# A change to a kernel

A Trainium2 kernel in Tile. Each change is traced through the code before it is run; then its result is given, and at the end why.

## The inputs

The reference program's inputs, by name, type and shape:

~~~text
x: float32 [32, 256, 256]
ctx_1024: float32 [32, 256, 256]
mask_1x1xSxS2_ik0: int32 [1, 1, 256, 256]
L0_attn_Wqa: float32 [256, 64]
L0_attn_Wqb: float32 [64, 256]
L0_attn_Wkva: float32 [256, 32]
L0_attn_Wkvb: float32 [32, 128]
L0_attn_Wout: float32 [256, 256]
L0_attn_bout: float32 [256]
L0_xattn_wq: float32 [256, 256]
L0_xattn_bq: float32 [256]
L0_xattn_wk: float32 [256, 256]
L0_xattn_bk: float32 [256]
L0_xattn_wv: float32 [256, 256]
L0_xattn_bv: float32 [256]
L0_xattn_wo: float32 [256, 256]
L0_xattn_bo: float32 [256]
L0_ffn_w1: float32 [1024, 256]
L0_ffn_b1: float32 [1024]
L0_ffn_w2: float32 [256, 1024]
L0_ffn_b2: float32 [256]
~~~

## The kernel

This version passes the check below.

~~~python
from contextlib import ExitStack
import numpy as np
import concourse.bass as bass
import concourse.tile as tile
from concourse import mybir
from concourse.masks import make_identity
from concourse._compat import with_exitstack
F32 = mybir.dt.float32
F32R = mybir.dt.float32r
BF16 = mybir.dt.bfloat16
F16 = mybir.dt.float16
F8 = mybir.dt.float8e4
I32 = mybir.dt.int32
AF = mybir.ActivationFunctionType
ALU = mybir.AluOpType
AX = mybir.AxisListType
PSUM = bass.MemoryType.PSUM
B, S, E = 32, 256, 256
H, KVH, D = 16, 4, 16
QL, KVL, FF = 64, 32, 1024
P = 128
G = 4
HB = 32
TOK = 2 * S
NI = B * S // TOK
NT = TOK // P
EC = E // P
FC = FF // P
SCALE = D ** -0.5
NEG_CAUSAL = -1.0e30
NEG_MASK = -float(2 ** 32)
HIGHEST = 3.0e38
NO_CAP = float(2 ** 100)
EPS = 1e-5
@with_exitstack
def decoder_layer(
    ctx: ExitStack,
    tc: tile.TileContext,
    x, ctxT, mask,
    w_a, w_q, w_k, w_v, w_out, b_out,
    x_wq, x_bq, x_wk, x_bk, x_wv, x_bv, x_wo, x_bo,
    f_w1, f_b1, f_w2, f_b2,
    cossin, ones2, low, sel,
    out,
):
    nc = tc.nc
    const = ctx.enter_context(tc.tile_pool(name="const", bufs=1))
    act = ctx.enter_context(tc.tile_pool(name="act", bufs=2))
    sm = ctx.enter_context(tc.tile_pool(name="sm", bufs=2))
    p_sc = ctx.enter_context(tc.tile_pool(name="p_sc", bufs=3, space=PSUM))
    p_mm = ctx.enter_context(tc.tile_pool(name="p_mm", bufs=2, space=PSUM))
    def mm_bank(name):
        return p_mm.tile([P, 512], F32, tag="mm", name=name)
    def two_banks(name):
        return p_sc.tile([P, 2, 512], F32, tag="sc", name=name)
    def fetch(t, src):
        nc.sync.dma_start(out=t, in_=src)
        return t
    def load(name, src):
        return fetch(const.tile(list(src.shape), src.dtype, name=name), src)
    def load_x(i):
        xt = act.tile([P, NT, E], F32, tag="x", name=f"x_{i}", bufs=5)
        return fetch(xt, x[i * TOK : (i + 1) * TOK, :].rearrange("(t p) e -> p t e", p=P))
    def load_ctx(i):
        ct = act.tile([P, EC, TOK], F32, tag="ctxT", name=f"ctxT_{i}", bufs=1)
        return fetch(ct, ctxT[:, i * TOK : (i + 1) * TOK].rearrange("(c p) t -> p c t", p=P))
    half = const.tile([P, NT], F32, name="half")
    nc.vector.memset(half, -0.5)
    ident = const.tile([P, P], F32, name="ident")
    make_identity(nc, ident)
    ident_r = const.tile([P, P], F32R, name="ident_r")
    nc.vector.tensor_copy(ident_r, ident)
    mask_t = act.tile([P, 2, 2, S], F32, tag="x", name="mask_t", bufs=5)
    first = load_x(0)
    wa_sb = load("wa_sb", w_a)
    bout_sb = load("bout_sb", b_out)
    wk_f = fetch(sm.tile([P, 2, E], F32, tag="hl", name="wk_f", bufs=3), w_k)
    wq_f = fetch(sm.tile([P, 2, E], F32, tag="hl", name="wq_f", bufs=3), w_q)
    cs_sb = load("cs_sb", cossin)
    wv_f = fetch(sm.tile([P, KVH * D], F32, tag="ms", name="wv_f"), w_v)
    low_sb = load("low_sb", low)
    ones2_f = fetch(sm.tile([P, P], F32, tag="nmT", name="ones2_f"), ones2)
    sel_f = fetch(act.tile([4 * H, 4, P], F32, tag="oT", name="sel_f"), sel)
    wk_s = const.tile([P, 2, E], F32R, name="wk_s")
    wq_s = [const.tile([P, 2, E], F32R, name=f"wq_{h}") for h in "hl"]
    wv_s = const.tile([P, KVH * D], F32R, name="wv_s")
    ones2_sb = const.tile([P, P], F32R, name="ones2_sb")
    sel_sb = const.tile([4 * H, 4, P], F32R, name="sel_sb")
    causal_qk = const.tile([P, S], BF16, name="causal_qk")
    mb_qk = const.tile([P, 2, S], BF16, name="mb_qk")
    cap_kq = const.tile([P, 2, S], BF16, name="cap_kq")
    keep = const.tile([P, S], BF16, name="keep")
    w2_q = const.tile([P, FC, E], F8, name="w2_q")
    b2_q = const.tile([P, E], F16, name="b2_q")
    def latent_weights():
        nc.scalar.copy(wq_s[0], wq_f)
        nc.gpsimd.tensor_tensor(wq_s[1], wq_f, wq_s[0].bitcast(F32), ALU.subtract)
        for w, f in ((wk_s, wk_f), (wv_s, wv_f)):
            hi = sm.tile(list(f.shape), F32R, tag="t", name="hi_w")
            nc.scalar.copy(hi, f)
            nc.vector.scalar_tensor_tensor(w, hi.bitcast(F32), low_sb, f, ALU.mult, ALU.add)
    def score_constants():
        nc.vector.tensor_copy(ones2_sb, ones2_f)
        nc.gpsimd.tensor_copy(sel_sb, sel_f)
        tri_f = sm.tile([P, S], F32, tag="t", name="tri_f")
        nc.gpsimd.memset(tri_f, 0.0)
        nc.gpsimd.affine_select(
            out=tri_f, in_=tri_f, compare_op=ALU.is_ge, fill=NEG_CAUSAL,
            base=P, pattern=[[-1, S]], channel_multiplier=1,
        )
        nc.vector.tensor_copy(causal_qk, tri_f)
    def striped(name, shape, n, column):
        tiles = []
        for i in range(n):
            t = const.tile(shape, F32, name=f"{name}_{i}")
            nc.gpsimd.memset(t, 0.0)
            if column is not None:
                nc.gpsimd.memset(t[:, :, :, column : column + 1], 1.0)
            tiles.append(t)
        return tiles
    maxima = [t.bitcast(F32R) for t in striped("maxima", [P, 2, 4, HB], 2, None)]
    v_self = striped("v_self", [P, NT, KVH, HB], 1, 1)[0]
    v_cross = striped("v_cross", [P, NT, H, HB], 1, 1)[0]
    mask_sb = mask_t[:, 0].bitcast(I32)
    w2_f = [
        act.tile([P, FC // 2, E], F32, tag=tag, name=f"w2_f{h}", bufs=1)
        for h, tag in enumerate(("hq", "xnF"))
    ]
    b2_f = sm.tile([P, E], F32, tag="y16", name="b2_f", bufs=1)
    later = {}
    for name, src in (
        ("xwk", x_wk), ("xbk", x_bk), ("xwv", x_wv), ("xbv", x_bv), ("wout", w_out),
        ("xwq", x_wq), ("xbq", x_bq), ("xwo", x_wo), ("xbo", x_bo), ("w1", f_w1), ("b1", f_b1),
    ):
        later[name] = (const.tile(list(src.shape), src.dtype, name=f"{name}_sb"), src)
    xwk_sb, xbk_sb, xwv_sb, xbv_sb, wout_sb, xwq_sb, xbq_sb, xwo_sb, xbo_sb, w1_sb, b1_sb = (
        t for t, _ in later.values()
    )
    def fetch_later(*names):
        for n in names:
            fetch(*later[n])
    def fetch_mask():
        fetch(mask_sb, mask.rearrange("(c p) k -> p c k", p=P))
    def fetch_w2(h):
        fetch(w2_f[h], f_w2[:, h * FC // 2 : (h + 1) * FC // 2, :])
        if h == 1:
            fetch(b2_f, f_b2)
    def cross_mask():
        masked = mask_t[:, 1]
        nc.vector.tensor_scalar(masked, mask_sb, 0.0, None, ALU.is_equal)
        allm = const.tile([P, 2], F32, name="allm")
        nc.vector.tensor_reduce(allm, masked, AX.X, ALU.min)
        keep_c = const.tile([P, 2], F32, name="keep_c")
        nc.vector.tensor_scalar(keep_c, allm, -1.0, 1.0, ALU.mult, ALU.add)
        keep_t = act.tile([P, 3, P], F32, tag="oT", name="keep_t")
        nc.vector.memset(keep_t[:, 2], 1.0)
        for c in range(2):
            nc.vector.tensor_scalar(
                masked[:, c, :], masked[:, c, :], keep_c[:, c : c + 1], NEG_MASK,
                ALU.mult, ALU.mult,
            )
            nc.vector.tensor_scalar(
                keep_t[:, c], keep_t[:, 2], keep_c[:, c : c + 1], None, ALU.mult
            )
        nc.vector.tensor_copy(mb_qk, masked)
        return masked, keep_t
    def cross_mask_rows(masked):
        ps = mm_bank("ps_mb")
        for kc in range(2):
            for qc in range(2):
                nc.tensor.transpose(
                    ps[:, kc * S + qc * P : kc * S + (qc + 1) * P],
                    masked[:, qc, kc * P : (kc + 1) * P], ident,
                )
        nc.vector.tensor_scalar(
            cap_kq.rearrange("p c q -> p (c q)"), ps, NO_CAP / -NEG_MASK, NO_CAP, ALU.mult, ALU.add
        )
    def kept_rows(keep_t):
        ps = mm_bank("ps_keep")
        for c in range(2):
            nc.tensor.matmul(
                ps[:, c * P : (c + 1) * P], keep_t[:, c], ident, start=True, stop=True
            )
        nc.vector.tensor_copy(keep, ps[:, :S])
    def values_bias():
        rows = act.tile([P, 3, P], F32, tag="oT", name="bias_rows")
        nc.vector.memset(rows[:, 2], 1.0)
        ps = mm_bank("ps_bias")
        for c in range(EC):
            nc.vector.tensor_scalar(rows[:, c], rows[:, 2], xbv_sb[:, c : c + 1], None, ALU.mult)
            nc.tensor.matmul(
                ps[:, :E], rows[:, c], xwo_sb[:, c, :], start=(c == 0), stop=(c == EC - 1)
            )
        nc.vector.tensor_tensor(xbo_sb, ps[:, :E], xbo_sb, ALU.add)
    def quantized(h):
        nc.vector.tensor_copy(
            w2_q[:, h * FC // 2 : (h + 1) * FC // 2, :], w2_f[h], saturate=False
        )
        if h == 1:
            nc.vector.tensor_copy(b2_q, b2_f)
    class Norm:
        def __init__(self, xin, name):
            self.x, self.name = xin, name
            self.stats = sm.tile([P, NT, 6], F32, tag="stats", name=f"stats_{name}")
            self.mv = sm.tile([P, NT, 2], F32, tag="mv", name=f"mv_{name}")
            self.ve = sm.tile([P, NT], F32, tag="ve", name=f"ve_{name}")
            self.rstd = sm.tile([P, NT], F32, tag="rstd", name=f"rstd_{name}")
            self.shift = sm.tile([P, NT], F32, tag="shift", name=f"shift_{name}")
            self.xn = act.tile([P, NT, E], F32, tag="xn", name=f"xn_{name}", bufs=1)
        def moments(self, t2):
            two = slice(2 * t2, 2 * t2 + 2)
            for t in range(2 * t2, 2 * t2 + 2):
                nc.vector.bn_stats(self.stats[:, t, :], self.x[:, t, :])
                nc.vector.bn_aggr(self.mv[:, t, :], self.stats[:, t, :])
            nc.gpsimd.tensor_scalar(self.ve[:, two], self.mv[:, two, 1], EPS, None, ALU.add)
            nc.gpsimd.tensor_tensor(self.rstd[:, two], self.ve[:, two], half[:, two], ALU.pow)
            nc.gpsimd.tensor_scalar(self.ve[:, two], self.mv[:, two, 0], -1.0, None, ALU.mult)
            nc.gpsimd.tensor_tensor(self.shift[:, two], self.ve[:, two], self.rstd[:, two], ALU.mult)
        def scaled(self, t2, row):
            two = slice(2 * t2, 2 * t2 + 2)
            for t in range(2 * t2, 2 * t2 + 2):
                nc.scalar.activation(
                    self.xn[:, t, :], self.x[:, t, :], AF.Identity,
                    bias=self.shift[:, t : t + 1], scale=self.rstd[:, t : t + 1],
                )
            if row is not None:
                nc.gpsimd.tensor_tensor(
                    self.x[:, two, :], self.x[:, two, :],
                    row.unsqueeze(1).to_broadcast([P, 2, E]), ALU.add,
                )
    def transposed(xn, xnT, c, name):
        ps = mm_bank(f"ps_T_{name}_{c}")
        for t in range(NT):
            nc.tensor.transpose(ps[:, t * P : (t + 1) * P], xn[:, t, c * P : (c + 1) * P], ident)
        nc.scalar.copy(xnT[:, c, :], ps)
    def spread(job, t, part, e):
        queue = nc.scalar if job.first and e == 1 else nc.sync
        queue.dma_start(out=t, in_=part[e * 64 : (e + 1) * 64])
    def queries(job, c, hl):
        for e in range(2):
            g = 2 * c + e
            t = act.tile([P, TOK], F32R, tag=f"q{g}{job.set}", name=f"q{g}_{job.name}", bufs=1)
            rows = t.bitcast(F32).rearrange("(r s) t -> s r t", s=2)
            for s in range(2):
                spread(job, rows[s], hl[:, s, :].bitcast(F32), e)
            job.q[g] = t
    def keys(job, c, hl):
        for e in range(2):
            g = 2 * c + e
            t = act.tile([P, 2, TOK], F32R, tag=f"k{g}{job.set}", name=f"k{g}_{job.name}", bufs=1)
            rows = t.bitcast(F32).rearrange("(r s) h t -> s r h t", s=2)
            for s in range(2):
                spread(job, rows[s], hl.bitcast(F32), e)
            job.k[g] = [t[:, h, :] for h in range(2)]
    def halves(name):
        return sm.tile([P, 2, TOK], F32R, tag="hl", name=f"hl_{name}", bufs=3)
    def split(name, r, n=P):
        hl = halves(name)
        nc.scalar.copy(hl[:n, 0, :], r[:n])
        nc.gpsimd.tensor_tensor(hl[:n, 1, :], r[:n], hl[:n, 0, :].bitcast(F32), ALU.subtract)
        return hl
    def rope(name, parts, a, b, r):
        ps = mm_bank(f"ps_r_{name}")
        for m in range(2):
            for n, w in enumerate(parts):
                nc.tensor.matmul(
                    ps[:, m * S : (m + 1) * S], w[:, m, :], a[:, b * S : (b + 1) * S],
                    start=(n == 0), stop=(n == len(parts) - 1),
                )
        t = sm.tile([P, 2, S], F32, tag="t", name=f"t_{name}")
        nc.vector.tensor_tensor(t, ps.rearrange("p (m s) -> p m s", m=2), cs_sb, ALU.mult)
        nc.gpsimd.tensor_tensor(r[:, b * S : (b + 1) * S], t[:, 0, :], t[:, 1, :], ALU.add)
    def dense_pair(ps, t2, lhs, w, chunks):
        for t in range(2):
            for c in range(chunks):
                o = (2 * t2 + t) * P
                nc.tensor.matmul(
                    ps[:, t * E : (t + 1) * E], lhs[:, c, o : o + P], w[:, c, :],
                    start=(c == 0), stop=(c == chunks - 1),
                )
    class Job:
        def __init__(self, name, n, causal):
            self.name, self.set, self.causal, self.first = name, n % 2, causal, n == 0
            self.q, self.k = {}, {}
            self.num = {}
            self.mx, self.nmT, self.wT = {}, {}, {}
    units = [(g, b) for g in range(G) for b in range(2)]
    turn = [0]
    def row_max(job, u):
        g, b = units[u]
        mx = maxima[turn[0] % len(maxima)]
        turn[0] += 1
        pts = [two_banks(f"s1_{job.name}_{u}_{hp}") for hp in range(2)]
        for c in range(2):
            w = (c + 1) * P if job.causal else S
            for n, k_ in enumerate(job.k[g]):
                for j in range(4):
                    r = j * HB
                    nc.tensor.matmul(
                        pts[j // 2][:, j % 2, c * S : c * S + w],
                        job.q[g][r : r + HB, b * S + c * P : b * S + (c + 1) * P],
                        k_[r : r + HB, b * S : b * S + w],
                        start=(c == 0 and n == 0), stop=(c == 1 and n == 1),
                    )
        m = sm.tile([P, 2, 4], F32, tag="m", name=f"m_{job.name}_{u}")
        for j in range(4):
            for c in range(2):
                w = (c + 1) * P if job.causal else S
                ms = sm.tile([P, S], F32, tag="ms", name=f"ms_{job.name}_{u}_{j}_{c}")
                nc.vector.tensor_tensor_reduce(
                    ms[:, :w], pts[j // 2][:, j % 2, c * S : c * S + w],
                    causal_qk[:, S - w :] if job.causal else mb_qk[:, c, :],
                    -1.0, HIGHEST, ALU.add, ALU.min, m[:, c, j : j + 1],
                )
        nc.gpsimd.tensor_copy(mx[:, :, :, 0], m)
        nc.gpsimd.tensor_tensor(
            mx[:, :, :, 1], m, mx.bitcast(F32)[:, :, :, 0], ALU.subtract
        )
        job.mx[u] = mx
    def max_rows(job, u):
        mx = job.mx.pop(u)
        ps = mm_bank(f"ps_max_{job.name}_{u}")
        for c in range(2):
            nc.tensor.matmul(
                ps[:, c * P : (c + 1) * P], mx[:, c].rearrange("p j r -> p (j r)"), ident_r,
                start=True, stop=True,
            )
        nmT = sm.tile([P, S], F32R, tag="nmT", name=f"nmT_{job.name}_{u}")
        nc.scalar.copy(nmT, ps[:, :S])
        job.nmT[u] = nmT
    waiting = []
    def catch_up():
        cap = cap_kq.rearrange("p c q -> p (c q)").unsqueeze(1).to_broadcast([P, 2, 2 * S])
        while waiting:
            wT = waiting.pop(0)
            nc.vector.tensor_tensor(wT, wT, cap, ALU.min)
    def weigh(job, u):
        g, b = units[u]
        nmT = job.nmT.pop(u)
        pts = [two_banks(f"s2_{job.name}_{u}_{hp}") for hp in range(2)]
        for c in range(2):
            q0 = c * P if job.causal else 0
            kc = slice(b * S + c * P, b * S + (c + 1) * P)
            for n in range(3):
                for j in range(4):
                    r = j * HB
                    nc.tensor.matmul(
                        pts[j // 2][:, j % 2, c * S : c * S + S - q0],
                        job.k[g][n][r : r + HB, kc] if n < 2 else ones2_sb[r : r + HB, :],
                        job.q[g][r : r + HB, b * S + q0 : (b + 1) * S]
                        if n < 2 else nmT[r : r + HB, q0:S],
                        start=(c == 0 and n == 0), stop=(c == 1 and n == 2),
                    )
        job.wT[u] = pts
    def exponential(job, u, hp):
        n = S + P if job.causal else 2 * S
        for pt in [job.wT[u][hp]]:
            wT = sm.tile([P, 2, 2 * S], F32, tag=f"wT{hp}", name=f"wT_{job.name}_{u}_{hp}", bufs=3)
            nc.scalar.activation(wT[:, :, :n], pt[:, :, :n], AF.Exp, scale=SCALE)
            if job.causal:
                for jj in range(2):
                    o = wT[:, jj, :].rearrange("p (c x) -> p c x", c=4)[:, ::2, :]
                    nc.gpsimd.affine_select(
                        out=o, in_=o, compare_op=ALU.is_ge, fill=0.0, base=0,
                        pattern=[[0, 2], [1, P]], channel_multiplier=-1,
                    )
            else:
                waiting.append(wT)
            job.wT[u][hp] = wT
    def values(job, u):
        g, b = units[u]
        av = mm_bank(f"av_{job.name}_{u}")
        wTs = job.wT.pop(u)
        for c in range(2):
            q0 = c * P if job.causal else 0
            for j in range(4):
                head = g if job.causal else 4 * g + j
                nc.tensor.matmul(
                    av[j * HB : (j + 1) * HB, q0:S],
                    job.v[:, 2 * b + c, head, :],
                    wTs[j // 2][:, j % 2, c * S : c * S + S - q0],
                    start=(c == 0), stop=(c == 1),
                )
        if b == 0:
            job.num[g] = sm.tile([P, TOK], F32, tag="num", name=f"num_{job.name}_{g}")
        nc.scalar.copy(job.num[g][:, b * S : (b + 1) * S], av[:, :S])
        if b == 1:
            gather(job, g, job.num.pop(g))
    def gather(job, g, num):
        if g == 0:
            job.oT = act.tile([P, EC, TOK], F32, tag="oT", name=f"oT_{job.name}")
            job.den = sm.tile([2 * H, S], F32, tag="den", name=f"den_{job.name}", bufs=1)
        for b in range(2):
            nc.sync.dma_start(
                out=job.den[b * H + 4 * g : b * H + 4 * g + 4, :],
                in_=num[1::HB, b * S : (b + 1) * S],
            )
        nc.sync.dma_start(
            out=job.oT[g % 2 * 64 : g % 2 * 64 + 64, g // 2, :],
            in_=num.rearrange("(r s) t -> s r t", s=2)[0],
        )
    def invert(job):
        job.rec_f = sm.tile([2 * H, S], F32, tag="rec", name=f"rec_{job.name}", bufs=1)
        nc.vector.reciprocal(job.rec_f, job.den)
    def rounded(job):
        job.rec = sm.tile([4 * H, S], F32R, tag="rechl", name=f"rechl_{job.name}", bufs=1)
        hi = job.rec[: 2 * H]
        nc.scalar.copy(hi, job.rec_f)
        nc.gpsimd.tensor_tensor(job.rec[2 * H :], job.rec_f, hi.bitcast(F32), ALU.subtract)
    def divide(job, c):
        ps = mm_bank(f"ps_d_{job.name}_{c}")
        for b in range(2):
            nc.tensor.matmul(
                ps[:, b * S : (b + 1) * S], sel_sb[:, 2 * c + b, :], job.rec,
                start=True, stop=True,
            )
        nc.vector.tensor_tensor(job.oT[:, c, :], ps, job.oT[:, c, :], ALU.mult)
    jobs, steps = [], []
    order = [("a", 0), ("a", 1)]
    for i in range(NI - 2):
        order += [("x", i), ("a", i + 2)]
    order += [("x", NI - 2), ("x", NI - 1)]
    where = {}
    for n, (kind, i) in enumerate(order):
        job = Job(f"{kind}{i}", n, kind == "a")
        where[kind, i] = (8 * n, job)
        steps += [(job, u) for u in range(8)]
    places = {}
    def at(pos, fn, rank=0):
        places.setdefault(round(2 * pos), []).append((rank, fn))
    def entries(i):
        s0, ja = where["a", i]
        c0, jx = where["x", i]
        st = {}
        tight = i in (0, NI - 1)
        def load():
            st["x"] = first if i == 0 else load_x(i)
        def ln(name, t2, pos, pos2):
            def moments():
                if t2 == 0:
                    st["norm"] = Norm(st["x"], f"{name}{i}")
                st["norm"].moments(t2)
            def scaled():
                st["norm"].scaled(t2, {"a": bout_sb, "x": xbo_sb, "f": None}[name])
            at(pos + (0 if name == "a" else 0.5), moments, 1)
            at(pos2, scaled, 1)
        def tr(name):
            def run():
                tag = "xnF" if name == "f" else "xnT"
                st["xnT"] = act.tile([P, EC, TOK], F32, tag=tag, name=f"xnT_{name}{i}", bufs=1)
                for c in range(EC):
                    transposed(st["norm"].xn, st["xnT"], c, f"{name}{i}")
            return run
        def lat():
            ps = mm_bank(f"ps_lat_{i}")
            for c in range(EC):
                nc.tensor.matmul(
                    ps[: QL + KVL, :], wa_sb[:, c, :], st["xnT"][:, c, :],
                    start=(c == 0), stop=(c == EC - 1),
                )
            n = QL + KVL
            r = sm.tile([P, TOK], F32, tag="r", name=f"rlat_{i}")
            nc.scalar.copy(r[:n], ps[:n])
            hl = split(f"lat_{i}", r, n).bitcast(F32)
            st["lq"] = sm.tile([P, TOK], F32R, tag="lq", name=f"lq_{i}", bufs=1)
            st["lk"] = sm.tile([P, TOK], F32R, tag="lk", name=f"lk_{i}", bufs=1)
            for s in range(4):
                nc.sync.dma_start(
                    out=st["lk"].bitcast(F32)[s * KVL : (s + 1) * KVL], in_=hl[QL:n, s % 2, :]
                )
            for s in range(2):
                nc.sync.dma_start(
                    out=st["lq"].bitcast(F32)[s * QL : (s + 1) * QL], in_=hl[:QL, s, :]
                )
        def rotated(kind, c, pos):
            def run():
                r = st[kind, c] = sm.tile([P, TOK], F32, tag="r", name=f"r{kind}_{i}_{c}")
                parts = [w[:, :, c * P : (c + 1) * P] for w in (wq_s if kind == "q" else [wk_s])]
                for b in range(2):
                    rope(f"{kind}{i}_{c}_{b}", parts, st["l" + kind], b, r)
            def behind():
                (keys if kind == "k" else queries)(ja, c, split(f"{kind}{i}_{c}", st[kind, c]))
            at(pos, run)
            at(pos + 0.5, behind, 1)
        def value():
            ja.v = v_self
            ps = mm_bank(f"ps_v_{i}")
            for t in range(NT):
                nc.tensor.matmul(
                    ps[:, t * KVH * D : (t + 1) * KVH * D],
                    st["lk"][:, t * P : (t + 1) * P], wv_s, start=True, stop=True,
                )
            nc.scalar.copy(
                ja.v[:, :, :, 0::2],
                ps[:, : NT * KVH * D].rearrange("p (t h d) -> p t h d", t=NT, h=KVH),
            )
        def out_proj(job, w, t2):
            def run():
                ps = mm_bank(f"ps_o_{job.name}_{t2}")
                dense_pair(ps, t2, job.oT, w, EC)
                y = st["x"][:, 2 * t2 : 2 * t2 + 2, :].rearrange("p t e -> p (t e)")
                nc.vector.tensor_tensor(y, ps, y, ALU.add)
            return run
        def ctx_in():
            st["ctx"] = load_ctx(i)
        def xkey(c, pos):
            def run():
                ps = mm_bank(f"ps_xk_{i}_{c}")
                for k in range(EC):
                    nc.tensor.matmul(
                        ps, xwk_sb[:, k, c * P : (c + 1) * P], st["ctx"][:, k, :],
                        start=(k == 0), stop=(k == EC - 1),
                    )
                r = st["xk", c] = sm.tile([P, TOK], F32, tag="r", name=f"rxk_{i}_{c}")
                nc.scalar.activation(r, ps, AF.Identity, bias=xbk_sb[:, c : c + 1])
            at(pos, run)
            at(pos + 0.5, lambda: keys(jx, c, split(f"xk{i}_{c}", st["xk", c])), 1)
        def xvalue(t2):
            def run():
                jx.v = v_cross
                ps = mm_bank(f"ps_xv_{i}_{t2}")
                dense_pair(ps, t2, st["ctx"], xwv_sb, EC)
                for t in range(2):
                    nc.scalar.copy(
                        jx.v[:, 2 * t2 + t, :, 0::2],
                        ps[:, t * E : (t + 1) * E].rearrange("p (h d) -> p h d", h=H),
                    )
            return run
        def xquery(c, pos):
            def run():
                ps = mm_bank(f"ps_xq_{i}_{c}")
                for k in range(EC):
                    nc.tensor.matmul(
                        ps, xwq_sb[:, k, c * P : (c + 1) * P], st["xnT"][:, k, :],
                        start=(k == 0), stop=(k == EC - 1),
                    )
                r = st["x", c] = sm.tile([P, TOK], F32, tag="r", name=f"rx_{i}_{c}")
                nc.scalar.activation(r, ps, AF.Identity, bias=xbq_sb[:, c : c + 1])
                rb = r.rearrange("p (b s) -> p b s", b=2)
                nc.gpsimd.tensor_tensor(
                    rb, rb, keep.unsqueeze(1).to_broadcast([P, 2, S]), ALU.mult
                )
            at(pos, run)
            at(pos + 0.5, lambda: queries(jx, c, split(f"xq{i}_{c}", st["x", c])), 1)
        def hidden(f):
            def run():
                if f == 0:
                    st["hq"] = act.tile([P, FC, TOK], F8, tag="hq", name=f"hq_{i}", bufs=1)
                ps = mm_bank(f"ps_h_{i}_{f}")
                for c in range(EC):
                    nc.tensor.matmul(
                        ps, w1_sb[:, c, f * P : (f + 1) * P], st["xnT"][:, c, :],
                        start=(c == 0), stop=(c == EC - 1),
                    )
                nc.scalar.activation(
                    st["hq"][:, f, :], ps, AF.Relu, bias=b1_sb[:, f : f + 1], saturate=False
                )
            return run
        def final(t2, pos):
            def run():
                ps = mm_bank(f"ps_y_{i}_{t2}")
                dense_pair(ps, t2, st["hq"], w2_q, FC)
                y16 = sm.tile([P, 2, E], F16, tag="y16", name=f"y16_{i}_{t2}", bufs=1)
                nc.vector.tensor_tensor(
                    y16, ps.rearrange("p (t e) -> p t e", t=2),
                    b2_q.unsqueeze(1).to_broadcast([P, 2, E]), ALU.add,
                )
                y = st["x"][:, 2 * t2 : 2 * t2 + 2, :]
                nc.gpsimd.tensor_tensor(y, y, y16, ALU.add)
            def store():
                o = i * TOK + 2 * t2 * P
                nc.sync.dma_start(
                    out=out[o : o + 2 * P, :].rearrange("(t p) e -> p t e", p=P),
                    in_=st["x"][:, 2 * t2 : 2 * t2 + 2, :],
                )
            at(pos, run)
            at(pos + 0.5, store, 1)
        if i == 0:
            p = dict(load=-16, m=(-14, -13.5), n=(-13, -12.5), tr=-12, lat=-11, k=(-9, 0.5), q=(-8, 1.5), v=2.5)
        elif i == 1:
            p = dict(load=-20, m=(-8, -7), n=(-7.5, -6.5), tr=-6, lat=-5, k=(-3.5, -1.5), q=(-2.5, -0.5), v=2.5)
        else:
            p = dict(load=-27, m=(-20, -18), n=(-16.5, -15.5), tr=-14, lat=-13, k=(-11.5, -6.5), q=(-10.5, -5.5), v=1)
        at(s0 + p["load"], load)
        for c in range(2):
            ln("a", c, s0 + p["m"][c], s0 + p["n"][c])
        at(s0 + p["tr"], tr("a"))
        at(s0 + p["lat"], lat)
        for c in range(EC):
            for kind in "kq":
                rotated(kind, c, s0 + p[kind][c])
        at(s0 + p["v"], value)
        if i in (0, NI - 1):
            p = dict(inv=11.5, div=12.5, o=(13, 13.5), n=(13.5, 14), tr=14.5, q=(-1, -0.5), k=(-5, -4), ctx=-8, v=(3.5, 4))
            if i == 0:
                p.update(ctx=-13, v=(-2, 0))
        else:
            p = dict(inv=12, div=14.5, o=(15.5, 16.5), n=(18.5, 18.5), tr=20, q=(-3, -1), k=(-8, 1), ctx=-13, v=(-2, 0))
            if i == NI - 2:
                p.update(k=(-8, -1.5), v=(-2, -0.5))
        p.update({
            NI - 2: dict(inv2=13, div2=14.5, o2=(15.5, 16.5), n2=(16.5, 17.5), tr2=18, h=[18.5 + f / 2 for f in range(FC)], y=(23.5, 24)),
            NI - 1: dict(inv2=12.5, div2=14, o2=(14.5, 15), n2=(15, 15.5), tr2=16.5, h=[17 + f / 2 for f in range(FC)], y=(21, 21.5)),
        }.get(i, dict(inv2=13, div2=14.5, o2=(15.5, 16.5), n2=(16.5, 17.5), tr2=18, h=(19, 19.5, 20, 20.5, 21, 21.5, 22, 23), y=(25.5, 26.5))))
        at(s0 + p["inv"], lambda: invert(ja), 1)
        at(s0 + p["inv"] + 0.5, lambda: rounded(ja), 1)
        at(c0 + p["ctx"], ctx_in)
        at(c0 + p["inv2"], lambda: invert(jx), 1)
        at(c0 + p["inv2"] + 0.5, lambda: rounded(jx), 1)
        for c in range(EC):
            at(s0 + p["div"], lambda c=c: divide(ja, c))
            at(s0 + p["o"][c], out_proj(ja, wout_sb, c))
            ln("x", c, s0 + p["o"][c], s0 + p["n"][c])
            xquery(c, c0 + p["q"][c])
            xkey(c, c0 + p["k"][c])
            at(c0 + p["v"][c], xvalue(c))
            at(c0 + p["div2"], lambda c=c: divide(jx, c))
            at(c0 + p["o2"][c], out_proj(jx, xwo_sb, c))
            ln("f", c, c0 + p["o2"][c], c0 + p["n2"][c])
            final(c, c0 + p["y"][c])
        at(s0 + p["tr"], tr("x"))
        at(c0 + p["tr2"], tr("f"))
        for f in range(FC):
            at(c0 + p["h"][f], hidden(f))
    for i in range(NI):
        entries(i)
    at(-11.5, latent_weights)
    at(-9.5, score_constants)
    at(-1, fetch_mask)
    at(0.5, lambda: fetch_later("xwk", "xbk", "xwv", "xbv"))
    at(2.5, lambda: fetch_later("wout", "xwq", "xbq", "xwo", "xbo"))
    for h in range(2):
        at(4 + h, lambda h=h: fetch_w2(h))
    at(6, lambda: fetch_later("w1", "b1"))
    found = []
    at(4, lambda: found.extend(cross_mask()))
    at(5, lambda: cross_mask_rows(found[0]))
    at(5.5, lambda: kept_rows(found[1]))
    at(6.5, values_bias)
    for h in range(2):
        at(7.5 + h, lambda h=h: quantized(h))
    ctx.enter_context(tc.manual_schedule(engines={mybir.EngineType.PE, mybir.EngineType.DVE, mybir.EngineType.Activation, mybir.EngineType.Pool, mybir.EngineType.SP}))
    n = len(steps)
    sums = {}
    for k, (job, u) in enumerate(steps):
        sums.setdefault(k + (3 if job.causal else 4), []).append((job, u))
    for p in range(min(places), max(places) + 1):
        s, b = p // 2, p % 2
        got = lambda lag: steps[s - lag] if s >= 0 and 0 <= s - lag < n else None
        if b == 0:
            if got(0):
                row_max(*got(0))
            if got(1):
                max_rows(*got(1))
        else:
            if got(2):
                weigh(*got(2))
                exponential(*got(2), 0)
            for unit in sums.get(s, []):
                values(*unit)
            if got(2):
                exponential(*got(2), 1)
        for rank in range(2):
            for r, fn in places.get(p, []):
                if r == rank:
                    fn()
            if b == 0 and rank == 0:
                catch_up()
def _column(b):
    return np.ascontiguousarray(b.reshape(-1, P).T)
def _chunks(w):
    return np.ascontiguousarray(w.reshape(-1, P, w.shape[1]).transpose(1, 0, 2))
def _swap(w):
    return w.reshape(w.shape[0], -1, 2)[:, :, ::-1].reshape(w.shape)
def _both(w):
    return np.ascontiguousarray(np.stack([w, _swap(w)], axis=1))
def _constants():
    inv = (np.float32(1.0) / np.float32(10000.0) ** (np.arange(0, D, 2, dtype=np.float32) / np.float32(D))).astype(np.float32)
    f = np.outer(np.arange(S, dtype=np.float32), inv).astype(np.float32)
    cs = np.zeros((P // D, D, 2, S), np.float32)
    c, s = np.cos(f).T, np.sin(f).T
    cs[:, 0::2, 0], cs[:, 1::2, 0] = c, c
    cs[:, 0::2, 1], cs[:, 1::2, 1] = -s, s
    sel = np.zeros((2, 2, 2, 8, 2, 2, 8, D), np.float32)
    for b in range(2):
        for c in range(2):
            for h in range(8):
                sel[:, b, c, h, c, b, h] = 1.0
    low = np.zeros((P, 1), np.float32)
    low[2 * KVL :] = -1.0
    ones2 = np.zeros((4, HB, P), np.float32)
    ones2[:, :2] = 1.0
    return {"cossin": cs.reshape(P, 2, S), "ones2": ones2.reshape(P, P), "low": low, "sel": sel.reshape(4 * H, 4, P)}
def _layout(a):
    wkvb = a["L0_attn_Wkvb"].reshape(KVL, KVH, D, 2)
    every = lambda b: np.ascontiguousarray(np.broadcast_to(b, (P, b.shape[0])))
    return {
        "x": a["x"].reshape(B * S, E),
        "ctxT": np.ascontiguousarray(a["ctx_1024"].reshape(B * S, E).T),
        "mask": a["mask_1x1xSxS2_ik0"].reshape(S, S),
        "w_a": _chunks(np.concatenate([a["L0_attn_Wqa"], a["L0_attn_Wkva"]], axis=1)),
        "w_q": np.tile(_both(a["L0_attn_Wqb"]), (2, 1, 1)),
        "w_k": np.tile(_both(np.repeat(wkvb[..., 0], H // KVH, axis=1).reshape(KVL, H * D)), (4, 1, 1)),
        "w_v": np.tile(wkvb[..., 1].reshape(KVL, KVH * D), (4, 1)),
        "w_out": _chunks(a["L0_attn_Wout"]),
        "b_out": every(a["L0_attn_bout"]),
        "x_wq": _chunks(a["L0_xattn_wq"].T),
        "x_bq": _column(a["L0_xattn_bq"]),
        "x_wk": _chunks(a["L0_xattn_wk"].T),
        "x_bk": _column(a["L0_xattn_bk"]),
        "x_wv": _chunks(a["L0_xattn_wv"].T),
        "x_bv": _column(a["L0_xattn_bv"]),
        "x_wo": _chunks(a["L0_xattn_wo"].T),
        "x_bo": every(a["L0_xattn_bo"]),
        "f_w1": _chunks(a["L0_ffn_w1"].T),
        "f_b1": np.ascontiguousarray(a["L0_ffn_b1"].reshape(FC, P).T),
        "f_w2": _chunks(a["L0_ffn_w2"].T),
        "f_b2": every(a["L0_ffn_b2"]),
        **_constants(),
    }
def kernel(**inputs):
    import concourse.bacc as _bacc
    from concourse.bass_utils import run_bass_kernel_spmd as _run
    arrays = _layout({k: np.asarray(v) for k, v in inputs.items()})
    nc = _bacc.Bacc("TRN2", target_bir_lowering=False, num_devices=1)
    feeds, args = {}, []
    for name, v in arrays.items():
        v = np.ascontiguousarray(v)
        feeds[f"in_{name}"] = v
        args.append(
            nc.dram_tensor(f"in_{name}", v.shape, mybir.dt.from_np(v.dtype), kind="ExternalInput").ap()
        )
    args.append(nc.dram_tensor("out_y", (B * S, E), F32, kind="ExternalOutput").ap())
    with tile.TileContext(nc) as tc:
        decoder_layer(tc, *args)
    r = _run(nc, [feeds], core_ids=[0])
    return r.results[0]["out_y"].reshape(B, S, E)
~~~

## The check

Each version is built for the chip and then run in the instruction-level simulator with its race detector on. The run must end, and the outputs must be finite and agree with the reference within bounds. A version can fail by a data race, a semaphore race, a deadlock, NaN or inf, wrong values, a read of memory that it has not written, or a refusal by the build. The simulator fills memory that was never written with NaN and refuses most reads of bytes that still belong to an earlier tile. Tile gives a tile its slot at its first write; tiles of one tag take their slots in the order in which the code first writes them, while other ready work may be reordered; a deadlock over slots is found when the kernel is built. The race detector takes semaphore waits and drains, with what follows from them, as order. Queue order serves between TensorE's matmuls and transposes, except in the row-tile case below; on another engine it does not order a compute instruction's write after an earlier compute instruction's read, whatever the distance. It also counts as data races, when nothing orders them, two engines on one PSUM bank and 32-partition quadrant, reads included; two matmuls from different row tiles of one tiling mode into one bank and quadrant; and two Pool instructions in which different Q7 cores both read or both write the same 16 partitions, the cores being counted from each operand's start partition. A wait on an engine's compute instruction covers its earlier compute instructions. Most reads of SBUF or PSUM bytes last written under another tensor's name are refused, padding included.

## Change 1, to the kernel above

~~~diff
--- before.py
+++ after.py
@@ -62,7 +62,10 @@
         xt = act.tile([P, NT, E], F32, tag="x", name=f"x_{i}", bufs=5)
         return fetch(xt, x[i * TOK : (i + 1) * TOK, :].rearrange("(t p) e -> p t e", p=P))
     def load_ctx(i):
-        ct = act.tile([P, EC, TOK], F32, tag="ctxT", name=f"ctxT_{i}", bufs=1)
+        ct = act.tile(
+            [P, EC, TOK], F32, name=f"ctxT_{i}",
+            **(dict(tag="x", bufs=5) if i == NI - 1 else dict(tag="ctxT", bufs=1)),
+        )
         return fetch(ct, ctxT[:, i * TOK : (i + 1) * TOK].rearrange("(c p) t -> p c t", p=P))
     half = const.tile([P, NT], F32, name="half")
     nc.vector.memset(half, -0.5)
@@ -415,11 +418,11 @@
                 start=True, stop=True,
             )
         nc.vector.tensor_tensor(job.oT[:, c, :], ps, job.oT[:, c, :], ALU.mult)
-    jobs, steps = [], []
-    order = [("a", 0), ("a", 1)]
-    for i in range(NI - 2):
-        order += [("x", i), ("a", i + 2)]
-    order += [("x", NI - 2), ("x", NI - 1)]
+    steps = []
+    order = [("a", 0), ("a", 1), ("a", 2), ("x", 0), ("x", 1)]
+    for i in range(3, NI - 1):
+        order += [("a", i), ("x", i - 1)]
+    order[-1:] = [("a", NI - 1), ("x", NI - 3), ("x", NI - 2), ("x", NI - 1)]
     where = {}
     for n, (kind, i) in enumerate(order):
         job = Job(f"{kind}{i}", n, kind == "a")
@@ -432,7 +435,6 @@
         s0, ja = where["a", i]
         c0, jx = where["x", i]
         st = {}
-        tight = i in (0, NI - 1)
         def load():
             st["x"] = first if i == 0 else load_x(i)
         def ln(name, t2, pos, pos2):
@@ -575,12 +577,15 @@
                 )
             at(pos, run)
             at(pos + 0.5, store, 1)
-        if i == 0:
-            p = dict(load=-16, m=(-14, -13.5), n=(-13, -12.5), tr=-12, lat=-11, k=(-9, 0.5), q=(-8, 1.5), v=2.5)
-        elif i == 1:
-            p = dict(load=-20, m=(-8, -7), n=(-7.5, -6.5), tr=-6, lat=-5, k=(-3.5, -1.5), q=(-2.5, -0.5), v=2.5)
-        else:
-            p = dict(load=-27, m=(-20, -18), n=(-16.5, -15.5), tr=-14, lat=-13, k=(-11.5, -6.5), q=(-10.5, -5.5), v=1)
+        p = dict(load=-27, m=(-20, -18), n=(-16.5, -15.5), tr=-14, lat=-13, k=(-11.5, -6.5), q=(-10.5, -5.5), v=1)
+        p.update({
+            0: dict(load=-16, m=(-14, -13.5), n=(-13, -12.5), tr=-12, lat=-11, k=(-9, 0.5), q=(-8, 1.5), v=2.5),
+            1: dict(load=-20, m=(-8, -7), n=(-7.5, -6.5), tr=-6, lat=-5, k=(-3.5, -1.5), q=(-2.5, -0.5), v=2.5),
+            2: dict(load=-19, m=(-11, -10), n=(-9.5, -8.5), tr=-8, lat=-7, k=(-5.5, -2.5), q=(-4.5, -1.5), v=2.5),
+            4: dict(n=(-15, -14.5)),
+            5: dict(load=-24),
+            NI - 1: dict(m=(-17, -15), n=(-13.5, -12.5), tr=-12, lat=-11, k=(-9.5, -5.5), q=(-8.5, -4.5), v=2.5),
+        }.get(i, {}))
         at(s0 + p["load"], load)
         for c in range(2):
             ln("a", c, s0 + p["m"][c], s0 + p["n"][c])
@@ -590,18 +595,17 @@
             for kind in "kq":
                 rotated(kind, c, s0 + p[kind][c])
         at(s0 + p["v"], value)
-        if i in (0, NI - 1):
-            p = dict(inv=11.5, div=12.5, o=(13, 13.5), n=(13.5, 14), tr=14.5, q=(-1, -0.5), k=(-5, -4), ctx=-8, v=(3.5, 4))
-            if i == 0:
-                p.update(ctx=-13, v=(-2, 0))
-        else:
-            p = dict(inv=12, div=14.5, o=(15.5, 16.5), n=(18.5, 18.5), tr=20, q=(-3, -1), k=(-8, 1), ctx=-13, v=(-2, 0))
-            if i == NI - 2:
-                p.update(k=(-8, -1.5), v=(-2, -0.5))
+        p = dict(inv=12, div=14.5, o=(15.5, 16.5), n=(18.5, 18.5), tr=20, q=(-3, -1), k=(-8, 1), ctx=-13, v=(-2, 0))
+        p.update(inv2=13, div2=14.5, o2=(15.5, 16.5), n2=(16.5, 17.5), tr2=18, h=(19, 19.5, 20, 20.5, 21, 21.5, 22, 23), y=(25.5, 26.5))
+        eight = lambda pos: [pos + f / 2 for f in range(FC)]
         p.update({
-            NI - 2: dict(inv2=13, div2=14.5, o2=(15.5, 16.5), n2=(16.5, 17.5), tr2=18, h=[18.5 + f / 2 for f in range(FC)], y=(23.5, 24)),
-            NI - 1: dict(inv2=12.5, div2=14, o2=(14.5, 15), n2=(15, 15.5), tr2=16.5, h=[17 + f / 2 for f in range(FC)], y=(21, 21.5)),
-        }.get(i, dict(inv2=13, div2=14.5, o2=(15.5, 16.5), n2=(16.5, 17.5), tr2=18, h=(19, 19.5, 20, 20.5, 21, 21.5, 22, 23), y=(25.5, 26.5))))
+            0: dict(ctx=-21, k=(-8, -4), v=(-3, -2), inv2=12, div2=13.5, o2=(14.5, 15), n2=(15.5, 16), tr2=16.5, h=eight(17.5), y=(22.5, 23.5)),
+            1: dict(ctx=-9, k=(-6, -4), v=(3.5, 4)),
+            2: dict(ctx=-11, inv=16, div=18.5, o=(19.5, 20.5), n=(26.5, 26.5), tr=28),
+            NI - 3: dict(k=(-8, -5), v=(-3, -2), inv2=12, div2=13.5, o2=(14.5, 15), n2=(15.5, 16), tr2=16.5, h=eight(17), y=(21.5, 22)),
+            NI - 2: dict(ctx=-9, k=(-7, -5), v=(3.5, 4), inv2=12, div2=13.5, o2=(14.5, 15), n2=(15.5, 16), tr2=16.5, h=eight(17), y=(22.5, 23)),
+            NI - 1: dict(ctx=-14, k=(-7, -5), v=(3.5, 4), inv2=12, div2=13.5, o2=(14, 14.5), n2=(14.5, 15), tr2=16, h=eight(17.5), y=(22, 22.5)),
+        }.get(i, {}))
         at(s0 + p["inv"], lambda: invert(ja), 1)
         at(s0 + p["inv"] + 0.5, lambda: rounded(ja), 1)
         at(c0 + p["ctx"], ctx_in)
~~~

### Trace

1. The diff, hunk by hunk.
 - `load_ctx`: the last context tile moves from tag `ctxT` (1 slot) to tag `x` (5 slots).
 - `order`: the job order changes, and with it the `s0`/`c0` of a2, x0, x13 and a15, their `q`/`k` set parity, and the order of tags `den`, `oT`. `jobs` goes.
 - `tight` is removed; it was unused.
 - The "a" table: new positions for tiles 0, 1, 2, 4, 5 and 15 (load, moments, scale, latent, rope, value).
 - The "x" table: new positions for 0, 1, 2, 13, 14 and 15 (context, keys, values, invert, divide, projections, hidden, store).
 No PSUM shape, operand or semaphore is edited.

2. Order by hand. NI = 8192/512 = 16. The list starts a0 a1 a2 x0 x1, then a3 x2 a4 x3 … a14 and x13. The slice assignment replaces that x13 with a15 x13 x14 x15, giving 32 jobs.
 Starts: a0 0, a1 8, a2 16, x0 24, x1 32, a3 40, x2 48, a4 56, a5 72, x10 176, a14 216, a15 224, x13 232, x14 240, x15 248. Every (kind, i) occurs once, so `where` is complete.

3. Is a single `v_self` overwritten too early in the runs of causal jobs? a1's `value` is at 10.5. a0's last `values` is at step 7+3 = 10, second half, and is called before `places`. a2's is at 18.5, after a1's last in the same half step. a15's is at 226.5, likewise after a14's. First uses come one step later. The call order closes this.

4. Tag `lk`, one slot. `lat` for 2 is at 16-7 = 9, while `value` of a1 reads `lk_1` at 10.5. The SP copies into `lk_2` must wait for a PE matmul written later. Does PE need an SP copy issued after 9 to get to 10.5? Row maxima of step 10 use q/k group 1 of a1, copied at 5 and 6. The `hl` tiles of 7 and 8 were already sent. `num_a0_3`, first written at 9.5, needs the gather of 6.5. PE arrives, so this reversed wait resolves.

5. Tag `oT`, two slots. oT_a2 starts at 20.5, after a0's last projection at 16.5; oT_x0 at 29.5, after a1's at 24.5; oT_x1 at 37.5, after a2's at 16+20.5 = 36.5. Each predecessor has been written out first, so no conflict.

6. Tag `den`, one slot. `gather` writes `job.den` on `nc.sync` at the second unit of each job. For x0 that is step 25+4 = 29, position 29.5. The earlier holder is den_a2, released by `nc.vector.reciprocal(job.rec_f, job.den)` at `s0 + p["inv"]` = 16+16 = 32, rank 1. So SP meets a copy that waits for DVE at 32.
 Can DVE reach 32? At 32, `row_max(*got(0))` runs before `places`; its job is x1, unit 0, and its reductions precede the invert on DVE. They read matmuls that need `job.q[0]` of x1. `xquery(0)` is at 32-3 = 29 and its `queries` at 29.5, rank 1. Those `spread` copies use `nc.sync`, because only job 0 has `first`. In code they follow the gather, since `values` is called before `places`.
 The chain is: q copy behind den_x0 on SP, den_x0 behind invert(a2), invert(a2) behind row_max(x1, 0) on DVE, row_max behind the q copy. That is a cycle if SP and DVE keep code order. The schedule line lists both: `manual_schedule(engines={... DVE ... SP})`.
 Before the change the reversed case was x's invert at c0+13 against the next causal gather at c0+12.5. Nothing DVE did in that half step needed a new SP copy, so it was harmless.

7. Tag `x`, five slots. First writes: x_0 at once, x_1 at -12, x_2 at -3, mask at -1, x_3 at 13, x_4 at 29 (in the mask's slot). x_5 is loaded at 72-24 = 48, rank 0. x_0's second store is at 24+23.5+0.5 = 48, rank 1, also on `nc.sync`. x_1 to x_4 are still live; x_1 is stored at 59.
 So x_5's load waits for a store that stands behind it in the same SP code order. `for rank in range(2)` runs rank 0 first. Nothing else frees a slot. This closes a cycle on SP alone.

8. The same tag near the end. x_15 keeps `load=-27`, hence 224-27 = 197. Live then are x_10 to x_14 (x_14 loaded at 189). x_10's last store is at 176+26.5+0.5 = 203, on SP. The load again precedes the store that frees its slot, by six steps.
 Before the change a15 started at 232, its load was at 205, and the store at 203 came first. The usual spacing was load 16i-35 against store 16i-37, so the old table kept this order.

9. ctx_15 in tag `x`: its load is at 248-14 = 234; x_11 was stored at 219, so a slot is free of that conflict. The shape is [P, 2, 512] F32, 4096 bytes per partition, the same as [P, 4, 256] F32. Space is unchanged.

10. Does anything let SP pass a blocked copy? The body of `manual_schedule` is not printed. The name and the engine set say that these queues follow the written order. The Trainium skill's overview says each engine has its own instruction stream and program counter, so a blocked wait on SP holds what stands behind it. If the builder could reorder SP copies, the cycles of steps 6 to 8 would vanish; that is the remaining doubt.

11. Weighing. No data race or numeric change appears: Tile still makes all waits, and the value tiles are ordered. Three slot waits point backward in SP's written order: den_x0 at 29.5, x_5 at 48, x_15 at 197. The first met is den_x0, and x_5 and x_15 each fail independently. The forecast is a slot deadlock found at build.

Verdict before the run: it deadlocks (chance of passing: 23 in 100).

### Result

The version deadlocked.

~~~text
DeadlockException: Deadlock detected!
Tile den_x0_3519 (needed by I-3520, InstDMACopy from kernel.py::397) is waiting for a slot of tag 'den' of pool 'sm' (bufs=1); all of that tag's slots are held by den_a2_2525.
If the tiles on a line above must be live at the same time, raise bufs= for their tag or give some of them another tag.
  line 738, in kernel: with tile.TileContext(nc) as tc:
~~~

## Trying a fix

Step 6 found it: `den_x0` waits in the one slot of `den` held by `den_a2` until 32. Default `inv=12` frees it at 28. Steps 7 and 8 cover x_5 and x_15; the same slip strikes `lk` (213 before 217) and `rstd`/`shift` (third tile at 39).

~~~diff
--- before.py
+++ after.py
@@ -583,7 +583,8 @@
             1: dict(load=-20, m=(-8, -7), n=(-7.5, -6.5), tr=-6, lat=-5, k=(-3.5, -1.5), q=(-2.5, -0.5), v=2.5),
             2: dict(load=-19, m=(-11, -10), n=(-9.5, -8.5), tr=-8, lat=-7, k=(-5.5, -2.5), q=(-4.5, -1.5), v=2.5),
-            4: dict(n=(-15, -14.5)),
-            5: dict(load=-24),
-            NI - 1: dict(m=(-17, -15), n=(-13.5, -12.5), tr=-12, lat=-11, k=(-9.5, -5.5), q=(-8.5, -4.5), v=2.5),
+            4: dict(m=(-16, -15.5), n=(-15, -14.5)),
+            5: dict(load=-23),
+            NI - 2: dict(v=-4),
+            NI - 1: dict(load=-20, m=(-17, -15), n=(-13.5, -12.5), tr=-12, lat=-11, k=(-9.5, -5.5), q=(-8.5, -4.5), v=2.5),
         }.get(i, {}))
         at(s0 + p["load"], load)
@@ -602,5 +603,5 @@
             0: dict(ctx=-21, k=(-8, -4), v=(-3, -2), inv2=12, div2=13.5, o2=(14.5, 15), n2=(15.5, 16), tr2=16.5, h=eight(17.5), y=(22.5, 23.5)),
             1: dict(ctx=-9, k=(-6, -4), v=(3.5, 4)),
-            2: dict(ctx=-11, inv=16, div=18.5, o=(19.5, 20.5), n=(26.5, 26.5), tr=28),
+            2: dict(ctx=-11, div=18.5, o=(19.5, 20.5), n=(26.5, 26.5), tr=28),
             NI - 3: dict(k=(-8, -5), v=(-3, -2), inv2=12, div2=13.5, o2=(14.5, 15), n2=(15.5, 16), tr2=16.5, h=eight(17), y=(21.5, 22)),
             NI - 2: dict(ctx=-9, k=(-7, -5), v=(3.5, 4), inv2=12, div2=13.5, o2=(14.5, 15), n2=(15.5, 16), tr2=16.5, h=eight(17), y=(22.5, 23)),
~~~

Inversion at 28 precedes the gather at 29.5. Loads at 49 and 204 follow the stores at 48 and 203. Value 14 at 212 follows the last a13 read at 210.5 and precedes latent 213. Tile 4's moments at 40 follow f0's last scale, leaving two live `rstd`. No space is added. The reversed `lk_2` wait at 9 and the usual cross-to-causal `den` wait remain; a missed slot order is the main risk. Chance of passing: 82 in 100.

The patched version passed the check.

The run confirms that the five edited positions together pass; the patched version was not run on a chip. For the check the patch cures the fault by moving positions, with no slot added. No run tested the edits for x_5, x_15, `lk` or `rstd`/`shift` alone, so those are not proven. It gives up the late inversion of a2 and the early loads and tile 4 moments. By the code, a third slot for `rstd` and `shift` would also break the wait there.

## Why change 1 failed

With one slot, the next tile's first write needs the old tile's last read, and that read must not depend on work queued behind the write. The rule follows from the slot count and the written order of the queues. Before the change every causal job had its invert at s0+12 or earlier, ahead of the next job's first gather: s0+12.5 for a0, whose invert was at 11.5, and s0+13.5 for the others.

On a chip. The build stops while the instructions are being ordered, so no program exists and nothing reaches a chip.

The trace in hindsight. Step 6 decided it, and its positions recount correctly. Step 1 is false in giving tiles 0 and 1 new positions in the "a" table: their entries equal those of the old branches, and a0 and a1 still start at 0 and 8. Step 11 is false in "Three slot waits point backward": `lk_15` is a fourth that likely blocks, and harmless ones, such as `lk_2` of step 4, point backward too. Step 4 tested only tile 2. In the failing version `lat` 15 runs at 213 and `value` of a14 at 217, while the rope of a15 at 214.5 already needs `lk_15` on PE.

The trace also missed `rstd` and `shift`: with x2 and a4 holding both slots, f0's moments at 39 wait for ACT scalings at 41.5 or later, which stand behind f0's own at 39.5. Both faults are read from the code; no run showed either.

The patched version mends these places and those of steps 7 and 8. Step 10 rested on the unprinted `manual_schedule`; the result settles its doubt for `den`.

To carry over. When jobs are reordered under a manual schedule, recompute for each pool tag the position of the next tile's first write against the last reads that free its slot, and follow what those reads wait for, across all the queues, to see whether it leads to work that stands behind that write.
